# A change to a kernel

A Trainium2 kernel in raw Bass. Each change is traced through the code before it is run; then its result is given, and at the end why.

## The inputs

From the reference program:

~~~python
kernel_name = 'mk_gnn_resnorm_d1_gnn_r64_a62aba'
_drawn_inputs = setup_inputs
def setup_inputs(seed: int=0):
    np.random.seed(seed)
    _w = jnp.asarray
    def _rec_inputs():
        import jax
        import jax.numpy as jnp
        _gk = jax.random.key(seed)
        x = -0.0003713 + 1 * jax.random.normal(jax.random.fold_in(_gk, 1), (100000, 128), jnp.float32)
        src = jax.random.randint(jax.random.fold_in(_gk, 2), (50000,), 0, 100000, jnp.int32)
        dst = jnp.minimum((100000 * jax.random.uniform(jax.random.fold_in(_gk, 3), (50000,)) ** 2.0).astype(jnp.int32), 99999)
        _o = jnp.argsort(dst, stable=True)
        src = src[_o]
        dst = dst[_o]
        edge_attr_64 = 0.000155561 + 1.00019 * jax.random.normal(jax.random.fold_in(_gk, 11), (50000, 64), jnp.float32)
        return (x, src, dst, edge_attr_64)
    x, src, dst, edge_attr_64 = _rec_inputs()
    def _L0_gnn_setup():
        import jax, jax.numpy as jnp
        import numpy as np
        N, E, D, ED = (100000, 9375, 128, 64)
        RMS_EPS = 1.1920929e-07
        DEG_POWER = 0.5
        key = jax.random.key(seed)
        ks = jax.random.split(key, 12)
        s = 0.05
        return {'x': jax.random.normal(ks[0], (N, D), jnp.float32), 'edge_index': jax.random.randint(ks[1], (2, E), 0, N, jnp.int32), 'edge_attr': jax.random.normal(ks[2], (E, ED), jnp.float32), 'W1n': jax.random.normal(ks[3], (D, D), jnp.float32) * s, 'b1n': jnp.zeros((D,), jnp.float32), 'W2n': jax.random.normal(ks[4], (D, D), jnp.float32) * s, 'b2n': jnp.zeros((D,), jnp.float32), 'W1e': jax.random.normal(ks[5], (ED, D), jnp.float32) * s, 'b1e': jnp.zeros((D,), jnp.float32), 'W2e': jax.random.normal(ks[6], (D, D), jnp.float32) * s, 'b2e': jnp.zeros((D,), jnp.float32), 'gin_eps': jnp.float32(0.0), 'rms_w': jnp.ones((D,), jnp.float32)}
    _L0_gnn_all = _L0_gnn_setup()
    _L0_gnn_in = {k: v for k, v in _L0_gnn_all.items() if k in ('W1n', 'b1n', 'W2n', 'b2n', 'W1e', 'b1e', 'W2e', 'b2e', 'gin_eps', 'rms_w')}
    del _L0_gnn_all
    return {'x': x, 'src': src, 'dst': dst, 'edge_attr_64': edge_attr_64, 'L0_gnn_W1n': _L0_gnn_in['W1n'], 'L0_gnn_b1n': _L0_gnn_in['b1n'], 'L0_gnn_W2n': _L0_gnn_in['W2n'], 'L0_gnn_b2n': _L0_gnn_in['b2n'], 'L0_gnn_W1e': _L0_gnn_in['W1e'], 'L0_gnn_b1e': _L0_gnn_in['b1e'], 'L0_gnn_W2e': _L0_gnn_in['W2e'], 'L0_gnn_b2e': _L0_gnn_in['b2e'], 'L0_gnn_gin_eps': _L0_gnn_in['gin_eps'], 'L0_gnn_rms_w': _L0_gnn_in['rms_w']}
def setup_inputs(seed=0):
    import zlib
    import numpy as np
    out = dict(_drawn_inputs(seed))
    spreads = {'L0_gnn_b1n': (0.0, 0.413),
     'L0_gnn_b2n': (0.0, 0.1),
     'L0_gnn_b1e': (0.0, 2.0),
     'L0_gnn_b2e': (0.0, 2.0),
     'L0_gnn_rms_w': (1.0, 0.2)}
    factors = {'edge_attr_64': 6.833, 'L0_gnn_W1e': 6.826, 'L0_gnn_W2e': 5.415}
    for name, (base, spread) in spreads.items():
        noise = np.random.default_rng([zlib.crc32(name.encode()), seed]).standard_normal(out[name].shape)
        drawn = base * np.exp(spread * noise) if base else spread * noise
        out[name] = jnp.asarray(drawn.astype(out[name].dtype))
    for name, factor in factors.items():
        out[name] = (out[name] * factor).astype(out[name].dtype)
    return out
~~~

## The kernel

This version passes the check below. Parts that the changes do not touch are left out, as marked.

~~~python
import concourse.bass as bass
from concourse import mybir
from contextlib import ExitStack
class Count:
    def __init__(self, i, per, base, first=1):
        self.i, self.per, self.base, self.first = i, per, base, first
    def __add__(self, k):
        return Count(self.i, self.per, self.base + k, self.first)
    def __sub__(self, k):
        return Count(self.i, self.per, self.base - k, self.first)
    def __mul__(self, k):
        return Count(self.i, self.per * k, self.base * k, self.first)
    def __floordiv__(self, k):
        assert self.per % k == 0
        return Count(self.i, self.per // k, self.base // k, self.first)
    def value(self):
        return self.i * self.per + self.base if self.base >= 0 else self.i * self.per - -self.base
def build(nc, x, src, dst, edge_attr, W1n, b1n, W2n, b2n, W1e, b1e, W2e, b2e, gin_eps, rms_w, out):
    f32 = mybir.dt.float32
    bf16 = mybir.dt.bfloat16
    f16 = mybir.dt.float16
    i32 = mybir.dt.int32
    ALU = mybir.AluOpType
    ACT = mybir.ActivationFunctionType
    P = 128
    N, D = x.shape
    E, ED = edge_attr.shape
    RMS_EPS = 1.1920929e-07
    EPS_FLOOR = 1e-12
    LN_EPS = 1e-05
    TB = 4
    W = TB * P
    T = -(-E // P)
    BATCHES = -(-T // TB)
    BATCHES += BATCHES % 2
    CW = BATCHES * TB
    CH = -(-CW // P)
    LAST_P = E - (P - 1) * T
    FIN_B, FIN_J = (T - 1) // TB, (T - 1) % TB
    assert 0 < LAST_P < T and FIN_B == BATCHES - 1 and FIN_J < TB - 1
    NO_NODE = 2 * N
    XS = 32
    HQ = 4
    EA_TAIL = 14
    assert XS % HQ == 0 and (BATCHES - EA_TAIL) * TB <= LAST_P
    SKIP = 1000000.0
    BIG = 65536.0
    HIGH = -(-N // P)
    HIGH += HIGH % 2
    HCH = -(-HIGH // P)
    DIGIT = 2048
    assert E < 65504 and (N + P) * 2 < 2 ** 24
    NPP = N // P
    NREM = N - NPP * P
    BN = 16
    SPB = BN // TB
    BLOCKS = -(-(NPP + 1) // BN)
    LASTC = NPP - (BLOCKS - 1) * BN
    assert 0 < LASTC < BN
    STEPS = SPB * BLOCKS
    XR, AR = 4, 4
    RR, ZR = 4, 16
    OUT_LAG = 6
    agg_d = nc.dram_tensor("agg_scratch", (N + P, D), f32)
    high_d = nc.dram_tensor("src_high_scratch", (CH * P * P,), f16)
    agg_rows = agg_d[:, :]
    with ExitStack() as ctx:
        def sb(name, shape, dt=f32):
            return ctx.enter_context(nc.sbuf_tensor(name, shape, dt))
        def sem(name):
            return ctx.enter_context(nc.semaphore(name))
        def sems(name, n):
            return [sem(f"{name}{i}") for i in range(n)]
        ident = sb("ident", [P, P])
# ... lines 75 to 97 left out
        def sb(name, shape, dt=f32):
            return early.enter_context(nc.sbuf_tensor(name, shape, dt))
# ... lines 100 to 116 left out
        ds = sb("ds", [P, 2, TB])
# ... lines 118 to 143 left out
        def sb(name, shape, dt=f32):
            return counting.enter_context(nc.sbuf_tensor(name, shape, dt))
# ... lines 146 to 157 left out
        def sb(name, shape, dt=f32):
            return early.enter_context(nc.sbuf_tensor(name, shape, dt))
# ... lines 160 to 166 left out
        def sb(name, shape, dt=f32):
            return persistent.enter_context(nc.sbuf_tensor(name, shape, dt))
        res = sb("res", [P, RR, TB, D])
        xn = sb("xn", [P, XR, BN, D])
        on = sb("on", [P, 2, BN, D])
        ag = sb("ag", [P, AR, BN, D])
# ... lines 173 to 176 left out
        squares = sb("squares", [P, 4, TB, D])
        ssq = sb("ssq", [P, 4, BN])
        rms = sb("rms", [P, 4, TB])
        stats = sb("stats", [P, 2, BN, 6])
        mean2 = sb("mean2", [P, 2, BN])
        apart2 = sb("apart2", [P, 2, BN])
        within = sb("within", [P, 2, BN])
        between = sb("between", [P, 2, BN])
        total = sb("total", [P, 2, BN])
        variance = sb("variance", [P, 2, BN])
        spread = sb("spread", [P, 2, BN])
        neg_mean = sb("neg_mean", [P, 4, BN])
        offset = sb("offset", [P, 4, BN])
        rstd = sb("rstd", [P, 4, BN])
        ps = [ctx.enter_context(nc.psum_tensor(f"bank{i}", [P, 512], f32)) for i in range(8)]
        pads_set = sem("pads_set")
# ... lines 193 to 215 left out
        cnt_ready = sem("cnt_ready")
        cnt_turned = sem("cnt_turned")
        digits_ready = sem("digits_ready")
        ends_ready = sem("ends_ready")
        ends_turned = sem("ends_turned")
        lengths_ready = sem("lengths_ready")
        dd_ready = sem("dd_ready")
        dd_scaled = sem("dd_scaled")
        lists_ready = sem("lists_ready")
        ea_in = sems("ea_in", 2)
        xs_in = sems("xs_in", XS)
        highq_in = sems("highq_in", HQ)
        picks_ready = sem("picks_ready")
        counts_picked = sem("counts_picked")
        deg_picked = sem("deg_picked")
        deg_floored = sem("deg_floored")
        deg_ready = sem("deg_ready")
        ds_ready = sem("ds_ready")
        eaT_done = sem("eaT_done")
        eaT_ready = sem("eaT_ready")
        h_done = sem("h_done")
        h_ready = sem("h_ready")
        m_done = sem("m_done")
        msg_ready = sem("msg_ready")
        weighed = sem("weighed")
        summed = sem("summed")
        scaled_ready = sem("scaled_ready")
        scattered = sems("scattered", 2)
        fin_summed = sem("fin_summed")
        fin_scaled = sem("fin_scaled")
        fin_added = sem("fin_added")
        xn_in = sems("xn_in", XR)
        ag_in = sems("ag_in", AR)
        out_sent = sems("out_sent", 2)
        cT_done = sem("cT_done")
        cT_ready = sem("cT_ready")
        hn_done = sem("hn_done")
        hn_ready = sem("hn_ready")
        o_done = sem("o_done")
        w_set = sem("w_set")
        res_ready = sem("res_ready")
        ssq_ready = sem("ssq_ready")
        rms_ready = sem("rms_ready")
        xsc_ready = sem("xsc_ready")
        q_ready = sem("q_ready")
        z_ready = sem("z_ready")
        stats_ready = sem("stats_ready")
        parts_ready = sem("parts_ready")
        between_ready = sem("between_ready")
        total_ready = sem("total_ready")
        variance_ready = sem("variance_ready")
        mean_ready = sem("mean_ready")
        spread_ready = sem("spread_ready")
        rstd_ready = sem("rstd_ready")
        fin_ready = sem("fin_ready")
        fin_last = sem("fin_last")
        offset_ready = sem("offset_ready")
        sp_passed = sem("sp_passed")
        pool_passed = sem("pool_passed")
        pe_passed = sem("pe_passed")
        block = ctx.enter_context(nc.Block())
        def at(n):
            return n.value() if isinstance(n, Count) else n
        def need(eng, s, value):
            if isinstance(value, Count):
                assert value.per * value.first + value.base > 0
            if not (isinstance(value, int) and value <= 0):
                eng.wait_ge(s, at(value))
        def apart(eng, passed):
            eng.sem_inc(passed, 1)
        def run(eng, total, unroll, step, tail=0, head=1, peel=0, begin=0):
            rounds = total // unroll - peel
            for n in range(begin, head * unroll):
                step(n, n % unroll)
            with eng.Fori(head, rounds) as i:
                for u in range(unroll):
                    step(Count(i, unroll, u, head), u)
            for n in range(rounds * unroll, total + tail):
                step(n, n % unroll)
        def live(n, total):
            return not isinstance(n, int) or 0 <= n < total
        def block_loads(B, ring):
            return (B // ring + 1 + (isinstance(B, int) and B == BLOCKS - 1)) * 16
        def place(n, u):
            return n // SPB, (u // SPB) % XR, (u // SPB) % AR, (u % SPB) * TB
        ZERO_FIRST = 12
        ZERO_DMAS = BLOCKS + 2 if NPP % BN else BLOCKS + 1
        WEIGHTS = 8
        def ea_rows(b):
            return max(0, min(TB, LAST_P - b * TB))
        def ea_loaded(b):
            if isinstance(b, Count):
                return (b // 2 + 1) * 32
            return sum(32 if ea_rows(k) else 16 for k in range(b % 2, b + 1, 2))
        def plain(b):
            return min(TB, T - 1 - b * TB)
        x_main = x[0:NPP * P, :].rearrange("(p i) d -> p i d", p=P)
        ag_main = agg_d[0:NPP * P, :].rearrange("(p i) d -> p i d", p=P)
        out_main = out[0:NPP * P, :].rearrange("(p i) d -> p i d", p=P)
        @block.sync
        def _(sp):
# ... lines 317 to 323 left out
            def zero(first, last):
                for c in range(first * BN, min(last * BN, NPP), BN):
                    w = min(BN, NPP - c)
                    sp.dma_start(ag_main[:, c:c + w, :], zeros[:, 0:w, :]).then_inc(agg_zeroed, 16)
# ... lines 328 to 333 left out
            zero(0, ZERO_FIRST)
            sp.dma_start(agg_d[NPP * P:N, :], zeros[0:NREM, 0, :]).then_inc(agg_zeroed, 16)
            sp.dma_start(agg_d[N:N + P, :], zeros[:, 0, :]).then_inc(agg_zeroed, 16)
            sp.wait_ge(high_ready, 1)
            sp.dma_start(high_d[:].rearrange("(k p c) -> p k c", p=P, c=P), high_b[:, :, :]).then_inc(high_out, 16)
            sp.wait_ge(high_out, 16)
            def high_load(b, s):
                need(sp, picks_ready, b - HQ + 1)
                apart(sp, sp_passed)
                sp.dma_start(highq[:, s, :],
                             high_d[bass.ds(at(b * W), W)].rearrange("(o c) -> o c", o=1).partition_broadcast(P)
                             ).then_inc(highq_in[s], 16)
            ea_main = edge_attr[0:(P - 1) * T, :].rearrange("(p t) d -> p t d", t=T)
            def edge_loads(b, u):
# ... lines 348 to 358 left out
                else:
                    sp.dma_start(ea[0:P - 1, s, :, :], ea_main[:, bass.ds(at(b * TB), TB), :]).then_inc(ea_in[s], 16)
                    sp.dma_start(ea[P - 1:P, s, :, :],
                                 edge_attr[bass.ds(at(b * TB + (P - 1) * T), TB), :].rearrange("(o t) d -> o t d", o=1)
                                 ).then_inc(ea_in[s], 16)
            def edge_and_high_loads(b, u):
                edge_loads(b, u)
                if live(b + HQ, BATCHES):
                    high_load(b + HQ, u % HQ)
# ... lines 368 to 375 left out
            def load_block(tile, slot, whole, view, B, landed):
                if isinstance(B, int) and B == BLOCKS - 1:
                    sp.dma_start(tile[:, slot, 0:LASTC, :], view[:, B * BN:NPP, :]).then_inc(landed, 16)
                    sp.dma_start(tile[0:NREM, slot, LASTC, :], whole[NPP * P:N, :]).then_inc(landed, 16)
                else:
                    sp.dma_start(tile[:, slot, :, :], view[:, bass.ds(at(B * BN), BN), :]).then_inc(landed, 16)
            sp.wait_ge(msg_ready, BATCHES - EA_TAIL)
            for B in range(XR):
                load_block(xn, B, x, x_main, B, xn_in[B])
            sp.wait_ge(fin_added, 16)
            def node_block(B, u):
                if live(B, BLOCKS):
                    need(sp, cT_done, (B - AR + 1) * SPB)
                    load_block(ag, u % AR, agg_d, ag_main, B, ag_in[u % AR])
                    if not isinstance(B, int) or B >= XR:
                        sp.wait_ge(xsc_ready, at((B - XR + 1) * SPB))
                        load_block(xn, u % XR, x, x_main, B, xn_in[u % XR])
                C, o = B - OUT_LAG, (u - OUT_LAG) % 2
                if live(C, BLOCKS):
                    need(sp, fin_ready, (C + 1) * SPB)
                    need(sp, fin_last, (C + 1) * SPB)
                    if isinstance(C, int) and C == BLOCKS - 1:
                        sp.dma_start(out_main[:, C * BN:NPP, :], on[:, o, 0:LASTC, :]).then_inc(out_sent[o], 16)
                        sp.dma_start(out[NPP * P:N, :], on[0:NREM, o, LASTC, :]).then_inc(out_sent[o], 16)
                    else:
                        sp.dma_start(out_main[:, bass.ds(at(C * BN), BN), :], on[:, o, :, :]).then_inc(out_sent[o], 16)
            run(sp, BLOCKS, XR, node_block, tail=OUT_LAG, head=2)
            for o in range(2):
                blocks = len(range(o, BLOCKS, 2))
                sp.wait_ge(out_sent[o], 16 * (blocks + int((BLOCKS - 1) % 2 == o)))
        @block.gpsimd
        def _(pool):
            pool.memset(src_x[:, :], 0).then_inc(pads_set, 1)
            pool.memset(dst_x[:, :], NO_NODE).then_inc(pads_set, 1)
            pool.memset(ident[:, :], 0.0).then_inc(consts, 1)
            pool.memset(low_m[:, :], 1.0).then_inc(consts, 1)
            pool.memset(up_m[:, :], 1.0).then_inc(consts, 1)
            pool.iota(iota_i[:, :], pattern=[[1, HIGH]], base=0, channel_multiplier=0).then_inc(consts, 1)
            pool.wait_ge(consts, 3)
            pool.affine_select(out=ident[:, :], in_=ident[:, :], compare_op=ALU.not_equal, fill=1.0, base=0,
                               pattern=[[-1, P]], channel_multiplier=1).then_inc(ident_s, 1)
            pool.iota(high_i[:, :], pattern=[[P, HCH]], base=0, channel_multiplier=1).then_inc(consts, 1)
# ... lines 418 to 422 left out
                               pattern=[[1, P]], channel_multiplier=-1).then_inc(consts, 1)
            pool.memset(ones_b[:, :], 1.0).then_inc(consts, 1)
            def gather(t):
                b, j = t // TB, t % TB
                if b >= XS and j == 0:
                    pool.wait_ge(msg_ready, b - XS + 1)
                pool.indirect_dma_start(out=xs[:, b % XS, j, :], out_offset=None, in_=x,
                                        in_offset=bass.IndirectOffsetOnAxis(ap=src_x[:, t:t + 1], axis=0)
                                        ).then_inc(xs_in[b % XS], 16)
            def scatter(t):
                b, j = t // TB, t % TB
                pool.wait_ge(scaled_ready, t + 1)
                pool.indirect_dma_start(out=agg_rows,
                                        out_offset=bass.IndirectOffsetOnAxis(ap=sca_i[:, t:t + 1], axis=0),
                                        in_=scaled[:, b % 2, j, :], in_offset=None,
                                        bounds_check=N - 1, oob_is_err=False).then_inc(scattered[b % 2], 16)
            pool.wait_ge(src_in, 32)
            ahead = XS * TB
            for t in range(ahead):
                gather(t)
            pool.wait_ge(agg_zeroed, ZERO_DMAS * 16)
            pool.wait_ge(lists_ready, 1)
            for t in range(T - 1):
                scatter(t)
                if t % TB == TB - 1:
                    for g in range(ahead + t - TB + 1, min(ahead + t + 1, T)):
                        gather(g)
            for s in range(2):
                pool.wait_ge(scattered[s], 16 * sum(plain(b) for b in range(s, BATCHES, 2)))
            pool.wait_ge(fin_scaled, 1)
            pool.indirect_dma_start(out=agg_rows, out_offset=bass.IndirectOffsetOnAxis(ap=fin_i[:, 0:1], axis=0),
                                    in_=scaled[:, FIN_B % 2, FIN_J, :], in_offset=None, bounds_check=N + P - 1,
                                    oob_is_err=True, compute_op=ALU.add).then_inc(fin_added, 16)
            def node_step(n, u):
                m, s = n - 6, (u - 6) % 4
                if live(m, STEPS):
                    _, xsl, _, h = place(m, u - 6)
                    pool.wait_ge(rms_ready, at(m + 1))
                    need(pool, z_ready, m - 1)
                    apart(pool, pool_passed)
                    for j in range(TB):
                        last = pool.tensor_scalar(xsc[:, s % 2, j, :], xn[:, xsl, h + j, :], rms[:, s, j:j + 1], 1.0,
                                                  ALU.mult, ALU.mult)
                    last.then_inc(xsc_ready, 1)
                m, v = n - 18, (u - 18) % ZR
                if live(m, STEPS):
                    B, o, h = m // SPB, ((u - 18) // SPB) % 2, ((u - 18) % SPB) * TB
                    if h == 0:
                        pool.wait_ge(mean_ready, at(B + 1))
                        pool.wait_ge(rstd_ready, at(B + 1))
                        need(pool, out_sent[o], B // 2 * 16)
                        apart(pool, pool_passed)
                    for j in range(TB - 1):
                        last = pool.tensor_scalar(on[:, o, h + j, :], z[:, v, j, :],
                                                  neg_mean[:, v // SPB, h + j:h + j + 1],
                                                  rstd[:, v // SPB, h + j:h + j + 1], ALU.add, ALU.mult)
                    last.then_inc(fin_ready, 1)
            run(pool, STEPS, SPB * XR, node_step, tail=18, head=2)
        @block.scalar
        def _(act):
            act.wait_ge(pads_set, 2)
            act.dma_start(dst_x[0:P - 1, 1:T + 1], dst[0:(P - 1) * T].rearrange("(p t) -> p t", t=T)).then_inc(dst_in, 16)
            act.dma_start(dst_x[P - 1:P, 1:LAST_P + 1], dst[(P - 1) * T:E].rearrange("(o t) -> o t", o=1)
                          ).then_inc(dst_in, 16)
            act.dma_start(dst_x[1:P - 1, 0:1], dst[T - 1:T - 1 + (P - 2) * T].rearrange("(p t) -> p t", t=T)[:, 0:1],
                          allow_slow_non_contiguous=True).then_inc(dst_in, 16)
            act.dma_start(dst_x[P - 1:P, 0:1], dst[(P - 1) * T - 1:(P - 1) * T].rearrange("(o t) -> o t", o=1)
                          ).then_inc(dst_in, 16)
            act.dma_start(dst_x[0:P - 2, T + 1:T + 2], dst[T:T + (P - 2) * T].rearrange("(p t) -> p t", t=T)[:, 0:1],
                          allow_slow_non_contiguous=True).then_inc(dst_in, 16)
            act.dma_start(dst_x[P - 2:P - 1, T + 1:T + 2], dst[(P - 1) * T:(P - 1) * T + 1].rearrange("(o t) -> o t", o=1)
                          ).then_inc(dst_in, 16)
            act.wait_ge(consts, 4)
            act.activation(iota_h[:, :], iota_i[:, :], ACT.Copy).then_inc(iota_set, 1)
            act.wait_ge(dst_in, 6 * 16)
            act.activation(dst_f[:, :], dst_x[:, :], ACT.Copy).then_inc(dst_set, 1)
            act.wait_ge(src_parts, 1)
            act.activation(src_hi[:, :, :].rearrange("p k c -> p (k c)")[:, 0:CW], src_hi_i[:, :], ACT.Copy
                           ).then_inc(src_cols, 1)
            act.activation(src_lo[:, :], src_lo_i[:, :], ACT.Copy).then_inc(src_cols, 1)
            act.wait_ge(high_turned, 1)
            act.activation(high_b[:, :, :].rearrange("p k c -> p (k c)"), ps[2][:, :], ACT.Copy).then_inc(high_ready, 1)
            act.wait_ge(dst_cols, 1)
            act.wait_ge(iota_set, 1)
            def count_step(b, u):
                s = u % 2
                need(act, counted, b - 1)
                for j in range(TB):
                    act.activation(steps[:, s, j, :], iota_h[:, 0:P], ACT.Sign,
                                   bias=dst_step[:, bass.ds(at(b * TB + j), 1)]).then_inc(steps_ready, 1)
            run(act, BATCHES, 2, count_step)
            act.wait_ge(lengths_ready, 2)
            act.activation(dd[:, :], length[:, :], ACT.Sqrt).then_inc(dd_ready, 1)
            act.activation(fin_dd[:, :], fin_len[:, :], ACT.Sqrt).then_inc(dd_ready, 1)
            def edge_step(b, u):
# ... lines 518 to 522 left out
                if live(b - 1, BATCHES):
# ... lines 524 to 526 left out
                    for j in range(TB):
                        last = act.activation(ps[6 + r][:, j * P:(j + 1) * P], msg[:, r, j, :], ACT.Copy,
                                              scale=ds[:, r, j:j + 1])
                    last.then_inc(weighed, 1)
                if live(b, BATCHES):
                    act.wait_ge(deg_ready, at(b + 1))
                    act.activation(ds[:, s, :], deg[:, s, :], ACT.Sqrt).then_inc(ds_ready, 1)
                    act.wait_ge(h_done, at(b + 1))
                    need(act, m_done, b - 1)
                    act.activation(he[:, s, :], ps[3][:, :], ACT.Relu, bias=b1e_c[:, 0:1]).then_inc(h_ready, 1)
                if live(b - 1, BATCHES):
                    need(act, scattered[r], (b - 1) // 2 * 16 * TB)
                    for j in range(plain(b - 1) if isinstance(b, int) else TB):
                        t = (b - 1) * TB + j
                        act.wait_ge(summed, at(t + 1))
                        act.activation(scaled[:, r, j, :], sums[:, r, j, :], ACT.Copy, scale=dd[:, bass.ds(at(t), 1)]
                                       ).then_inc(scaled_ready, 1)
            act.wait_ge(dd_scaled, 1)
            run(act, BATCHES, 2, edge_step, tail=1, head=2, peel=1)
            act.wait_ge(fin_summed, 1)
            act.activation(scaled[:, FIN_B % 2, FIN_J, :], ps[2][:, 0:D], ACT.Copy, scale=fin_dd[:, 0:1]
                           ).then_inc(fin_scaled, 1)
            def node_step(n, u):
                k, c = (n - 16) // SPB, ((u - 16) // SPB) % 4
                if u % SPB == 0 and live(k, BLOCKS):
                    act.wait_ge(variance_ready, at(k + 1))
                    need(act, rstd_ready, k - 1)
                    act.activation(spread[:, c % 2, :], variance[:, c % 2, :], ACT.Sqrt, bias=ln_eps[:, 0:1],
                                   scale=1.0 / D).then_inc(spread_ready, 1)
                m, v, s = n - 6, (u - 6) % ZR, (u - 6) % 4
                if live(m, STEPS):
                    act.wait_ge(ssq_ready, at(m + 1))
                    need(act, xsc_ready, m - 3)
                    act.activation(rms[:, s, :], ssq[:, v // SPB, s * TB:s * TB + TB], ACT.Sqrt, bias=rms_eps[:, 0:1],
                                   scale=1.0 / D).then_inc(rms_ready, 1)
                m, s = n - 2, (u - 2) % 2
                if live(m, STEPS):
                    act.wait_ge(cT_done, at(m + 1))
                    need(act, hn_done, m - 1)
                    act.activation(cT[:, s, :], ps[s][:, :], ACT.Copy).then_inc(cT_ready, 1)
                m, s = n - 3, (u - 3) % 2
                if live(m, STEPS):
                    act.wait_ge(hn_done, at(m + 1))
                    need(act, o_done, m - 1)
                    act.activation(hn[:, s, :], ps[2 + s][:, :], ACT.Relu, bias=b1n_c[:, 0:1]).then_inc(hn_ready, 1)
                m, v, s = n - 5, (u - 5) % ZR, (u - 5) % 4
                if live(m, STEPS):
                    act.wait_ge(res_ready, at(m + 1))
                    if s == 0:
                        need(act, variance_ready, m // SPB - 3)
                    for j in range(TB):
                        last = act.activation(squares[:, s, j, :], res[:, s, j, :], ACT.Square,
                                              accum_out=ssq[:, v // SPB, s * TB + j:s * TB + j + 1])
                    last.then_inc(ssq_ready, 1)
                m, v = n - 20, (u - 20) % ZR
                if live(m, STEPS):
                    B, o, h = m // SPB, ((u - 20) // SPB) % 2, ((u - 20) % SPB) * TB + TB - 1
                    act.wait_ge(offset_ready, at(B + 1))
                    if h < TB:
                        need(act, out_sent[o], B // 2 * 16)
                    act.activation(on[:, o, h, :], z[:, v, TB - 1, :], ACT.Identity, bias=offset[:, v // SPB, h:h + 1],
                                   scale=rstd[:, v // SPB, h:h + 1]).then_inc(fin_last, 1)
            run(act, STEPS, SPB * XR, node_step, tail=20, head=2)
        @block.vector
        def _(dve):
            done = [0]
            def link(ins):
                done[0] += 1
                ins.then_inc(dchain, 1)
                dve.wait_ge(dchain, done[0])
# ... lines 597 to 607 left out
            dve.tensor_copy(dst_hi[:, 0:T], hi_i[:, :])
            dve.tensor_scalar(dst_step[:, 0:T], lo_i[:, :], -1.0, 0.5, ALU.mult, ALU.add).then_inc(dst_cols, 1)
            dve.wait_ge(src_in, 32)
            dve.tensor_scalar(src_hi_i[:, :], src_x[:, :], 7, None, ALU.arith_shift_right)
# ... lines 612 to 621 left out
            def count_step(b, u):
                s = u % 2
                need(dve, counted, b - 1)
                for j in range(TB):
                    dve.tensor_scalar(oh_hi[:, s, j, :], iota_h[:, :], dst_hi[:, bass.ds(at(b * TB + j), 1)], None,
                                      ALU.is_equal).then_inc(high_hot, 1)
# ... lines 628 to 635 left out
            def pick_column(s, q, c):
                return dve.tensor_scalar(picks[:, s, c, :], highq[:, q, :], high_no[:, c:c + 1], None, ALU.is_equal)
            def pick_columns(b):
                dve.wait_ge(highq_in[b % HQ], 16)
                for c in range(HCH):
                    last = pick_column(b % 2, b % HQ, c)
                last.then_inc(picks_ready, 1)
# ... lines 643 to 686 left out
            link(dve.tensor_tensor(fin_len[:, :], fin_len[:, :], start[:, T - 1:T], ALU.add))
            link(dve.tensor_scalar(fin_len[:, :], fin_len[:, :], -1.0, BIG + 1.0, ALU.mult, ALU.add))
            dve.reciprocal(fin_len[:, :], fin_len[:, :]).then_inc(lengths_ready, 1)
            dve.tensor_scalar(flag[:, 0:1], edge3[:, 0:1], 0.0, None, ALU.is_equal)
            dve.tensor_scalar(flag[:, 1:2], dst_f[:, T:T + 1], float(N), None, ALU.is_lt)
            link(dve.tensor_tensor(away[:, :], dst_f[:, T:T + 1], fin_no[:, :], ALU.subtract))
            link(dve.tensor_tensor(flag[:, 0:1], flag[:, 0:1], flag[:, 1:2], ALU.mult))
            link(dve.scalar_tensor_tensor(fin_f[:, :], away[:, :], flag[:, 0:1], fin_no[:, :], ALU.mult, ALU.add))
            dve.tensor_copy(fin_i[:, :], fin_f[:, :]).then_inc(lists_ready, 1)
            dve.wait_ge(wts_in, 16 * WEIGHTS)
            link(dve.tensor_scalar(eps1[:, :], eps1[:, :], 1.0, None, ALU.add))
            dve.tensor_scalar(eps_sign[:, :], eps1[:, :], 0.0, 2.0, ALU.is_ge, ALU.mult)
            link(dve.scalar_tensor_tensor(eps_abs[:, :], eps1[:, :], -1.0, eps1[:, :], ALU.mult, ALU.max))
            link(dve.tensor_scalar(eps_abs[:, :], eps_abs[:, :], EPS_FLOOR, None, ALU.max))
            link(dve.scalar_tensor_tensor(eps1[:, :], eps_sign[:, :], -1.0, eps_abs[:, :], ALU.add, ALU.mult))
            dve.tensor_scalar(w1n[:, :], w1n[:, :], eps1[:, 0:1], None, ALU.mult)
            link(dve.reciprocal(eps_inv[:, :], eps1[:, :]))
# ... lines 704 to 707 left out
            def degrees(b, s):
                dve.wait_ge(counts_picked, at(b + 1))
                need(dve, ds_ready, b - 1)
                for j in range(TB):
                    last = dve.scalar_tensor_tensor(picked[:, s, j, :], iota_h[:, 0:P],
                                                    src_lo[:, bass.ds(at(b * TB + j), 1)],
                                                    ps[s][:, j * P:(j + 1) * P], ALU.is_equal, ALU.mult,
                                                    accum_out=deg[:, s, j:j + 1])
# ... lines 716 to 720 left out
            def sum_tile(b, u, j):
                s, t = u % 2, b * TB + j
                if j == 0:
                    dve.wait_ge(weighed, at(b + 1))
                    need(dve, scaled_ready, (b - 1) * TB)
                need(dve, summed, t)
                dve.scalar_tensor_tensor(sums[:, s, j, :], sums[:, (s - (j == 0)) % 2, (j - 1) % TB, :],
                                         cont[:, bass.ds(at(t), 1)], ps[6 + s][:, j * P:(j + 1) * P],
                                         ALU.mult, ALU.add).then_inc(summed, 1)
            def edge_step(b, u):
                s, q = u % 2, (u + 2) % HQ
                more = live(b + 2, BATCHES)
                if more:
                    dve.wait_ge(highq_in[q], at(((b + 2) // HQ + 1) * 16))
                    need(dve, counts_picked, b + 1)
                for j in range(TB):
                    if more:
                        pick_column(s, q, j)
                    if live(b - 1, BATCHES) and not (isinstance(b, int) and (b - 1) * TB + j >= T):
                        sum_tile(b - 1, u - 1, j)
                if more:
                    pick_column(s, q, TB)
                if live(b, BATCHES):
                    short = 16 * (TB - 1 - FIN_J) if isinstance(b, int) and b == FIN_B else 0
                    dve.wait_ge(xs_in[u], at((b // XS + 1) * 16 * TB - short))
                    dve.wait_ge(m_done, at(b + 1))
                    need(dve, weighed, b - 1)
                    dve.tensor_tensor(msg[:, s, :, :].rearrange("p j d -> p (j d)"), ps[4 + s][:, :],
                                      xs[:, u, :, :].rearrange("p j d -> p (j d)"), ALU.add).then_inc(msg_ready, 1)
                if more:
                    pick_column(s, q, TB + 1)
                if live(b + 1, BATCHES):
                    degrees(b + 1, 1 - s)
                if more:
                    pick_column(s, q, HCH - 1).then_inc(picks_ready, 1)
            degrees(0, 0)
            run(dve, BATCHES, XS, edge_step, tail=1, peel=1)
            dve.tensor_copy(ps[6][:, :].rearrange("p (j d) -> p j d", d=D),
                            rms_b[:, :].unsqueeze(1).to_broadcast([P, TB, D])).then_inc(w_set, 1)
            dve.wait_ge(w_set, 1)
            def node_step(n, u):
                m, s = n - 4, (u - 4) % RR
                if live(m, STEPS):
                    _, xsl, _, h = place(m, u - 4)
                    dve.wait_ge(o_done, at(m + 1))
                    need(dve, ssq_ready, m - RR + 1)
                    need(dve, q_ready, m - RR + 1)
                    dve.tensor_tensor(res[:, s, :, :].rearrange("p j d -> p (j d)"), ps[4 + s % 2][:, :],
                                      xn[:, xsl, h:h + TB, :].rearrange("p j d -> p (j d)"),
                                      ALU.add).then_inc(res_ready, 1)
                k, c = (n - 12) // SPB, ((u - 12) // SPB) % 2
                if u % SPB == 0 and live(k, BLOCKS):
                    dve.wait_ge(stats_ready, at((k + 1) * SPB))
                    dve.tensor_tensor(apart2[:, c, :], stats[:, c, :, 1], stats[:, c, :, 4], ALU.subtract)
                    dve.tensor_tensor(within[:, c, :], stats[:, c, :, 2], stats[:, c, :, 5], ALU.add)
                    dve.tensor_tensor(mean2[:, c, :], stats[:, c, :, 1], stats[:, c, :, 4], ALU.add
                                      ).then_inc(parts_ready, 1)
                m, v = n - 8, (u - 8) % ZR
                if live(m, STEPS):
                    dve.wait_ge(z_ready, at(m + 1))
                    need(dve, parts_ready, m // SPB - 1)
                    for j in range(TB):
                        last = dve.bn_stats(stats[:, (v // SPB) % 2, (v % SPB) * TB + j, :], z[:, v, j, :])
                    last.then_inc(stats_ready, 1)
                m, s = n - 7, (u - 7) % RR
                if live(m, STEPS):
                    dve.wait_ge(res_ready, at(m + 1))
                    need(dve, z_ready, m)
                    dve.tensor_tensor(ps[7][:, :], res[:, s, :, :].rearrange("p j d -> p (j d)"), ps[6][:, :],
                                      ALU.mult).then_inc(q_ready, 1)
                k, c = (n - 13) // SPB, ((u - 13) // SPB) % 4
                if u % SPB == 1 and live(k, BLOCKS):
                    dve.wait_ge(parts_ready, at(k + 1))
                    dve.scalar_tensor_tensor(between[:, c % 2, :], apart2[:, c % 2, :], 32.0, apart2[:, c % 2, :],
                                             ALU.mult, ALU.mult).then_inc(between_ready, 1)
                    need(dve, fin_ready, (k - 3) * SPB)
                    dve.tensor_scalar(neg_mean[:, c, :], mean2[:, c % 2, :], -0.5, None, ALU.mult
                                      ).then_inc(mean_ready, 1)
                k, c = (n - 14) // SPB, ((u - 14) // SPB) % 2
                if u % SPB == 2 and live(k, BLOCKS):
                    dve.wait_ge(between_ready, at(k + 1))
                    dve.tensor_tensor(total[:, c, :], between[:, c, :], within[:, c, :], ALU.add
                                      ).then_inc(total_ready, 1)
                k, c = (n - 15) // SPB, ((u - 15) // SPB) % 4
                if u % SPB == 3 and live(k, BLOCKS):
                    dve.wait_ge(total_ready, at(k + 1))
                    need(dve, spread_ready, k - 1)
                    dve.scalar_tensor_tensor(variance[:, c % 2, :], ssq[:, c, :], LN_EPS, total[:, c % 2, :],
                                             ALU.mult, ALU.add).then_inc(variance_ready, 1)
                k, c = (n - 17) // SPB, ((u - 17) // SPB) % 4
                if u % SPB == 1 and live(k, BLOCKS):
                    dve.wait_ge(spread_ready, at(k + 1))
                    need(dve, fin_last, (k - 3) * SPB)
                    dve.reciprocal(rstd[:, c, :], spread[:, c % 2, :]).then_inc(rstd_ready, 1)
                k, c = (n - 18) // SPB, ((u - 18) // SPB) % 4
                if u % SPB == 2 and live(k, BLOCKS):
                    dve.wait_ge(rstd_ready, at(k + 1))
                    dve.tensor_tensor(offset[:, c, :], neg_mean[:, c, :], rstd[:, c, :], ALU.mult
                                      ).then_inc(offset_ready, 1)
                m, v = n - 7, (u - 7) % ZR
                if live(m, STEPS):
                    dve.wait_ge(xsc_ready, at(m + 1))
                    dve.wait_ge(q_ready, at(m + 1))
                    need(dve, fin_ready, m - ZR + 1)
                    need(dve, fin_last, m - ZR + 1)
                    dve.tensor_tensor(z[:, v, :, :].rearrange("p j d -> p (j d)"), ps[7][:, :],
                                      xsc[:, v % 2, :, :].rearrange("p j d -> p (j d)"), ALU.add).then_inc(z_ready, 1)
            run(dve, STEPS, SPB * XR, node_step, tail=18, head=2)
        @block.tensor
        def _(pe):
            pe.wait_ge(ident_s, 1)
            pe.wait_ge(src_cols, 1)
            for c in range(CH):
                last = pe.transpose(ps[2][:, c * P:(c + 1) * P], src_hi[:, c, :], ident[:, :])
            last.then_inc(high_turned, 1)
            pe.wait_ge(bias_split, 1)
            for k in range(2):
                last = pe.transpose(ps[7][0:3, k * D:(k + 1) * D], bias_t[:, k, :], ident[:, :])
            last.then_inc(bias_turned, 1)
            def count_step(b, u):
                s = u % 2
                for j in range(TB):
                    pe.wait_ge(high_hot, at(b * TB + j + 1))
                    pe.wait_ge(steps_ready, at(b * TB + j + 1))
                    first = isinstance(b, int) and b == 0 and j == 0
                    end = isinstance(b, int) and b == BATCHES - 1 and j == TB - 1
                    pe.matmul(ps[0][:, :], steps[:, s, j, :], oh_hi[:, s, j, 0:512], start=first, stop=end)
                    last = pe.matmul(ps[1][:, 0:HIGH - 512], steps[:, s, j, :], oh_hi[:, s, j, 512:HIGH],
                                     start=first, stop=end)
                last.then_inc(counted, 1)
            run(pe, BATCHES, 2, count_step, peel=1)
            pe.wait_ge(cnt_ready, 1)
            for c in range(HCH):
                last = pe.transpose(ps[4 + c // 4][:, (c % 4) * P:(c % 4 + 1) * P], cnt[:, c * P:(c + 1) * P],
                                    ident[:, :])
            last.then_inc(cnt_turned, 1)
            pe.wait_ge(wts_in, 16 * WEIGHTS)
            pe.wait_ge(digits_ready, 1)
            def pick_counts(b, s, j):
                if j == 0:
                    pe.wait_ge(picks_ready, at(b + 1))
                    need(pe, deg_picked, b - 1)
                for c in range(HCH):
                    for d in range(2):
                        last = pe.matmul(ps[s][:, j * P:(j + 1) * P], picks[:, s, c, j * P:(j + 1) * P],
                                         digits[:, d, c * P:(c + 1) * P], start=c + d == 0,
                                         stop=c == HCH - 1 and d == 1)
                if j == TB - 1:
                    last.then_inc(counts_picked, 1)
            def edge_step(b, u):
# ... lines 871 to 874 left out
                for j in range(TB):
                    last = pe.transpose(ps[2][0:ED, j * P:(j + 1) * P], ea[:, s, j, :], ident[:, :])
                last.then_inc(eaT_done, 1)
                if live(b + 1, BATCHES):
# ... lines 879 to 881 left out
                need(pe, h_ready, b)
                pe.matmul(ps[3][:, :], w1e[:, :], eaT[:, s, :], start=True, stop=True).then_inc(h_done, 1)
                if live(b + 1, BATCHES):
                    pick_counts(b + 1, 1 - s, 2)
                need(pe, msg_ready, b - 1)
                pe.matmul(ps[4 + s][:, :], ones_b[:, :], bias[:, 0, :, :].rearrange("p j d -> p (j d)"),
                          start=True, stop=False)
                pe.wait_ge(h_ready, at(b + 1))
                for j in range(TB):
                    last = pe.matmul(ps[4 + s][:, j * P:(j + 1) * P], he[:, s, j * P:(j + 1) * P], w2e[:, :],
                                     start=False, stop=j == TB - 1)
                last.then_inc(m_done, 1)
                if live(b + 1, BATCHES):
                    pick_counts(b + 1, 1 - s, 3)
            for j in range(TB):
                pick_counts(0, 0, j)
            pe.wait_ge(ends_ready, 1)
            for k in range(3):
                last = pe.transpose(ps[3][:, k * P:(k + 1) * P], rows_b[:, k, :], ident[:, :])
            last.then_inc(ends_turned, 1)
            pe.wait_ge(consts, 10)
            pe.wait_ge(bias_ready, 1)
            pe.wait_ge(lists_ready, 1)
            run(pe, BATCHES, 2, edge_step, peel=EA_TAIL // 2)
            pe.wait_ge(summed, T)
            pe.matmul(ps[2][:, 0:D], same[:, :], sums[:, FIN_B % 2, FIN_J, :], start=True, stop=True
                      ).then_inc(fin_summed, 1)
            def node_step(n, u):
                m, s = n - 4, (u - 4) % 2
                if live(m, STEPS):
                    need(pe, res_ready, m - 1)
                    pe.matmul(ps[4 + s][:, :], ones_b[:, :], bias[:, 1, :, :].rearrange("p j d -> p (j d)"),
                              start=True, stop=False)
                    pe.wait_ge(hn_ready, at(m + 1))
                    for j in range(TB):
                        last = pe.matmul(ps[4 + s][:, j * P:(j + 1) * P], hn[:, s, j * P:(j + 1) * P], w2n[:, :],
                                         start=False, stop=j == TB - 1)
                    last.then_inc(o_done, 1)
                m, s = n - 1, (u - 1) % 2
                if live(m, STEPS):
                    B, xsl, asl, h = place(m, u - 1)
                    pe.wait_ge(xn_in[xsl], at(block_loads(B, XR)))
                    need(pe, cT_ready, m - 1)
                    for j in range(TB):
                        pe.matmul(ps[s][:, j * P:(j + 1) * P], xn[:, xsl, h + j, :], ident[:, :], is_transpose=True,
                                  start=j == 0, stop=False)
                    pe.wait_ge(ag_in[asl], at(block_loads(B, AR)))
                    for j in range(TB):
                        last = pe.matmul(ps[s][:, j * P:(j + 1) * P], ag[:, asl, h + j, :], ident[:, :],
                                         is_transpose=True, start=False, stop=j == TB - 1)
                    last.then_inc(cT_done, 1)
                m, s = n - 2, (u - 2) % 2
                if live(m, STEPS):
                    pe.wait_ge(cT_ready, at(m + 1))
                    need(pe, hn_ready, m - 1)
                    pe.matmul(ps[2 + s][:, :], w1n[:, :], cT[:, s, :], start=True, stop=True).then_inc(hn_done, 1)
            run(pe, STEPS, SPB * XR, node_step, tail=4)
_INS = ['x', 'src', 'dst', 'edge_attr_64', 'L0_gnn_W1n', 'L0_gnn_b1n', 'L0_gnn_W2n', 'L0_gnn_b2n', 'L0_gnn_W1e',
        'L0_gnn_b1e', 'L0_gnn_W2e', 'L0_gnn_b2e', 'L0_gnn_gin_eps', 'L0_gnn_rms_w']
def kernel(**inputs):
    import numpy as _np
    import concourse.bacc as _bacc
    from concourse import mybir as _mybir
    from concourse.bass_utils import run_bass_kernel_spmd as _run
    nc = _bacc.Bacc("TRN2", target_bir_lowering=False, num_devices=1)
    arrays, args = {}, []
    for name in _INS:
        a = _np.asarray(inputs[name])
        a = _np.ascontiguousarray(a.reshape(a.shape or (1,)))
        arrays[f"in_{name}"] = a
        args.append(nc.dram_tensor(f"in_{name}", a.shape, _mybir.dt.from_np(a.dtype), kind="ExternalInput").ap())
    out = nc.dram_tensor("out_0", arrays["in_x"].shape, _mybir.dt.float32, kind="ExternalOutput").ap()
    build(nc, *args, out)
    r = _run(nc, [arrays], core_ids=[0])
    return r.results[0]["out_0"]
~~~

## The check

Each version is built for the chip and then run in the instruction-level simulator with its race detector on. The run must end, and the outputs must be finite and agree with the reference within bounds. A version can fail by a data race, a semaphore race, a deadlock, NaN or inf, wrong values, a read of memory that it has not written, or a refusal by the build. The simulator fills memory that was never written with NaN and refuses most reads of bytes that still belong to an earlier tile. The race detector takes semaphore waits and drains, with what follows from them, as order. Queue order serves between TensorE's matmuls and transposes, except in the row-tile case below; on another engine it does not order a compute instruction's write after an earlier compute instruction's read, whatever the distance. It also counts as data races, when nothing orders them, two engines on one PSUM bank and 32-partition quadrant, reads included; two matmuls from different row tiles of one tiling mode into one bank and quadrant; and two Pool instructions in which different Q7 cores both read or both write the same 16 partitions, the cores being counted from each operand's start partition. A wait on an engine's compute instruction covers its earlier compute instructions. Most reads of SBUF or PSUM bytes last written under another tensor's name are refused, padding included.

## Change 1, to the kernel above

~~~diff
--- before.py
+++ after.py
@@ -246,6 +246,7 @@
         fin_added = sem("fin_added")
         xn_in = sems("xn_in", XR)
         ag_in = sems("ag_in", AR)
+        sum_in = sems("sum_in", AR)
         out_sent = sems("out_sent", 2)
         cT_done = sem("cT_done")
         cT_ready = sem("cT_ready")
@@ -453,7 +454,21 @@
             pool.indirect_dma_start(out=agg_rows, out_offset=bass.IndirectOffsetOnAxis(ap=fin_i[:, 0:1], axis=0),
                                     in_=scaled[:, FIN_B % 2, FIN_J, :], in_offset=None, bounds_check=N + P - 1,
                                     oob_is_err=True, compute_op=ALU.add).then_inc(fin_added, 16)
+            def add_block(B, a):
+                if isinstance(B, int) and B == BLOCKS - 1:
+                    pool.wait_ge(ag_in[a], block_loads(B, AR))
+                    pool.dma_start(ag[:, a, 0:LASTC, :], x_main[:, B * BN:NPP, :], accum_op=ALU.add
+                                   ).then_inc(sum_in[a], 16)
+                    pool.dma_start(ag[0:NREM, a, LASTC, :], x[NPP * P:N, :], accum_op=ALU.add).then_inc(sum_in[a], 16)
+                else:
+                    pool.wait_ge(ag_in[a], at(block_loads(B, AR)))
+                    pool.dma_start(ag[:, a, :, :], x_main[:, bass.ds(at(B * BN), BN), :], accum_op=ALU.add
+                                   ).then_inc(sum_in[a], 16)
+            add_block(0, 0)
             def node_step(n, u):
+                B = n // SPB + 1
+                if u % SPB == 0 and live(B, BLOCKS):
+                    add_block(B, (u // SPB + 1) % AR)
                 m, s = n - 6, (u - 6) % 4
                 if live(m, STEPS):
                     _, xsl, _, h = place(m, u - 6)
@@ -477,7 +492,7 @@
                                                   neg_mean[:, v // SPB, h + j:h + j + 1],
                                                   rstd[:, v // SPB, h + j:h + j + 1], ALU.add, ALU.mult)
                     last.then_inc(fin_ready, 1)
-            run(pool, STEPS, SPB * XR, node_step, tail=18, head=2)
+            run(pool, STEPS, SPB * XR, node_step, tail=18, head=2, peel=1)
         @block.scalar
         def _(act):
             act.wait_ge(pads_set, 2)
@@ -761,7 +776,8 @@
             def node_step(n, u):
                 m, s = n - 4, (u - 4) % RR
                 if live(m, STEPS):
-                    _, xsl, _, h = place(m, u - 4)
+                    B, xsl, _, h = place(m, u - 4)
+                    dve.wait_ge(xn_in[xsl], at(block_loads(B, XR)))
                     dve.wait_ge(o_done, at(m + 1))
                     need(dve, ssq_ready, m - RR + 1)
                     need(dve, q_ready, m - RR + 1)
@@ -919,16 +935,12 @@
                     last.then_inc(o_done, 1)
                 m, s = n - 1, (u - 1) % 2
                 if live(m, STEPS):
-                    B, xsl, asl, h = place(m, u - 1)
-                    pe.wait_ge(xn_in[xsl], at(block_loads(B, XR)))
+                    B, _, asl, h = place(m, u - 1)
+                    pe.wait_ge(sum_in[asl], at(block_loads(B, AR)))
                     need(pe, cT_ready, m - 1)
                     for j in range(TB):
-                        pe.matmul(ps[s][:, j * P:(j + 1) * P], xn[:, xsl, h + j, :], ident[:, :], is_transpose=True,
-                                  start=j == 0, stop=False)
-                    pe.wait_ge(ag_in[asl], at(block_loads(B, AR)))
-                    for j in range(TB):
                         last = pe.matmul(ps[s][:, j * P:(j + 1) * P], ag[:, asl, h + j, :], ident[:, :],
-                                         is_transpose=True, start=False, stop=j == TB - 1)
+                                         is_transpose=True, start=j == 0, stop=j == TB - 1)
                     last.then_inc(cT_done, 1)
                 m, s = n - 2, (u - 2) % 2
                 if live(m, STEPS):
~~~

### Trace

1. The diff, in order.
 - Four new semaphores, `sum_in = sems("sum_in", AR)`.
 - Pool gains `add_block`: wait on `ag_in[a]`, then an accumulating DMA from `x` into `ag` slot `a`, incrementing `sum_in[a]`. The last block has two such DMAs. `add_block(0, 0)` runs before the loop, and `node_step` calls block `n // SPB + 1` when `u % SPB == 0`.
 - Pool's `run` gets `peel=1`.
 - DVE's `res` stage gains a wait on `xn_in[xsl]`.
 - PE drops the `xn` transposes and the waits on `xn_in` and `ag_in`. It waits on `sum_in[asl]` and transposes `ag` alone, with `start=j == 0`, `stop=j == TB - 1` on `ps[s]`.

2. Constants. N=100000 gives NPP=781, NREM=32, BLOCKS=ceil(782/16)=49, LASTC=781-768=13, SPB=4, STEPS=196. XR=AR=4. The last block is 48, in slot 0.

3. Does the Pool loop index blocks rightly? `run` unrolls by 16. With peel=1, rounds=12-1=11. Steps 0..31 are plain integers, the Fori covers i=2..10 (n=32..175), and n=176..213 are integers again.
 - At n=0, 4, 8, 12 the blocks are 1, 2, 3, 4 and the slots `(u // 4 + 1) % 4` are 1, 2, 3, 0.
 - In the loop, u=12 gives B=Count(i,4,4), slot 0, and block_loads = (i+1+1)*16. For i=5, B=24, 24//4+1=7, 112. They agree.
 - Block 48 comes at n=188, which is in the integer tail, so the branch for the short block is taken: u=12, slot 0, wait 16*(12+1+1)=224. With rounds 12, n=188 would have lain inside the Fori; the peel avoids that. At n=192, B=49 is not live.

4. Is the DMA legal? The Trainium skill's DMA page puts per-element accumulate on GpSimd's SWDGE only, and this DMA is issued from Pool. It is fp32 to fp32, so no cast. Destination `ag[:, a, :, :]` is SBUF with partitions in dim 0. Each row is 16*128=2048 contiguous elements, and no destination element is named twice. The short-block pair covers columns 0..12 on 128 partitions and column 13 on partitions 0..31, which are disjoint. The `accum_op` spelling is not used elsewhere in the printed code (`compute_op` belongs to the indirect form); it is unknown builder behaviour.

5. Is the accumulate ordered after the SP load into the same bytes? Pool waits for the full `ag_in[a]` count before issuing: block 0 at 16, block 4 at 32, block 48 at 224 (12 earlier loads of 16, plus 32). SP gives exactly these: `load_block` increments 16 per block and twice for block 48. That is the full-count wait that the skill's DMA page demands before an accumulate beside another access.

6. Is the slot reused safely? SP loads block B after `need(sp, cT_done, (B - AR + 1) * SPB)`. For B=4, cT_done>=4: PE's four steps of block 0 have finished. Each waited for sum_in[0]>=16, so the accumulate had landed, and Pool's wait on ag_in[0]>=16 had passed. The next increments of both semaphores for that slot therefore follow every wait on the previous value. At block 48 both DMAs are needed for 224 on `sum_in[0]`, and the waiter asks for the total. No wait can be met by a mixture.

7. PE's counts. PE's loop runs n=16..191 with m=n-1. At u=0, B=Count(i,4,-1): slot (-1//4)%4=3, block_loads = i*16. For i=1, m=15, B=3, slot 3, 16: right. Block 48 is first reached at m=192, n=193, an integer, so 224 is used.

8. PSUM flags. Into `ps[s]`, j=0 has start and clears the bits of the bank; j=1..3 write disjoint 128-column ranges where the bits are clear, so they overwrite. Formerly the second four transposes added agg onto x; now the sum is made in SBUF beforehand. These are fp32 transposes of `x + agg`, where `agg` is pre-scaled for `w1n` times `eps1`, so the value is the same. In block 48, columns 14..15 and the unused part of 13 hold block 44's sums: written, finite, under the name `ag`, and not stored to `out`.

9. What went with PE's `xn_in` wait? Two other readers of `xn` relied on it: DVE's `res` add and Pool's `xsc`.
 - DVE now waits itself. DVE's loop covers n=32..191, m=n-4; at u=0, base -4 gives B=4i-1, slot 3, threshold i*16, correct. Block 48 arrives at n=196 as an integer: 224.
 - Pool's `xsc` waits `rms_ready`, which follows `ssq_ready`, which follows `res_ready`, issued by DVE after that wait.
 - SP's reload of `xn` waits `xsc_ready` for block B-4, hence also after DVE's read. The same chain places the next `xn_in` increment after DVE's wait.

10. Can Pool's in-order wait close a cycle? At n=4(B-1) Pool blocks on block B's load. Pool has by then issued xsc count 4B-10 and fin count 4B-22.
 - SP needs, for ag block B, cT_done>=4(B-3); and to leave node_block(B-1), xsc_ready>=4B-16, fin_ready>=4B-24, fin_last>=4B-24. The first two Pool counts suffice.
 - fin_last 4B-24 needs ACT step 4B-5. That step also asks cT_done for m=4B-7, which lies in block B-2; its accumulate was issued at Pool step 4(B-3). Its `squares` need res m=4B-10, from DVE step 4B-6; the DVE step before it asks xsc count 4B-13, below 4B-10.
 - For B=24: Pool at n=92 has xsc 86 and fin 74; SP needs 80 and 72; ACT step 91 needs cT of m=89 in block 22, and DVE step 89 needs xsc 83. All are available.
 - At the start, block 0's load waits only for fin_added, already issued by Pool before `add_block(0, 0)`. In the tail, B=48 at n=188 obeys the same inequalities. No cycle closes.

11. Neighbours on Pool: each DMA is asynchronous after its wait, and the following `tensor_scalar` touches xn, xsc, z and on, never `ag`. `apart` is not called in `add_block`; the printed SP code likewise issues `load_block` after a dynamic wait without it, and nothing printed makes it an ordering requirement. Four semaphores are the only new allocation, and no SBUF is added.

12. Weighing. The riskiest access is the read-modify-write of `ag` between the SP load and PE's transpose. `pool.wait_ge(ag_in[a], ...)` closes the first side, `pe.wait_ge(sum_in[asl], ...)` the second, and `cT_done` closes the reuse. The lost xn wait is restored on DVE, and the distance arithmetic leaves no deadlock. The remaining doubt is the builder's acceptance of the accumulating DMA with a dynamic source. The forecast is a pass.

Verdict before the run: it passes the check (chance of passing: 86 in 100).

### Result

The version passed the check. It also gave the right result on a Trainium2 chip.

## Why change 1 passed

A near version deadlocked:

~~~text
DeadlockException: Deadlock detected!
simulate(): machine quiescent with 32 timeline(s) still parked — deadlock:
  core 0 I-12085: parked on SemWait { wait: SyncWait { sync_type: semaphore, id: 211, ant_name: Some("res_ready"), wait_mode: sem_ge_reg, wait_value: None, wait_reg: Some("PE_tmp_12025") }, receive_overhead_ns: 29 }
  core 0 I-3444: parked on SemWait { wait: SyncWait { sync_type: semaphore, id: 198, ant_name: Some("ag_in3"), wait_mode: sem_ge_imm, wait_value: Some(32), wait_reg: None }, receive_overhead_ns: 8 }
[cut]
~~~

From that version to this one:

~~~diff
--- before.py
+++ after.py
@@ -465,10 +465,9 @@
                     pool.dma_start(ag[:, a, :, :], x_main[:, bass.ds(at(B * BN), BN), :], accum_op=ALU.add
                                    ).then_inc(sum_in[a], 16)
-            for B in range(2):
-                add_block(B, B)
+            add_block(0, 0)
             def node_step(n, u):
-                B = n // SPB + 2
+                B = n // SPB + 1
                 if u % SPB == 0 and live(B, BLOCKS):
-                    add_block(B, (u // SPB + 2) % AR)
+                    add_block(B, (u // SPB + 1) % AR)
                 m, s = n - 6, (u - 6) % 4
                 if live(m, STEPS):
~~~

The riskiest place is `pool.wait_ge(ag_in[a], ...)` inside Pool's in-order stream: Pool may wait only for a load that SP can reach without work Pool has yet to issue. SP loads block B in `node_block(B)`, after `node_block(B-1)` has waited for `fin_ready` >= 4B-24 (`C = B - OUT_LAG`).

With `B = n // SPB + 1`, Pool waits at n=4(B-1), having issued 4B-22 `fin_ready` increments, which is enough.

The near version used `n // SPB + 2`, so it waits at n=4(B-2) with 4B-26 issued, two short. The first live case is B=7: Pool stands at n=20 with 2, while SP in `node_block(6)` needs 4 for block 0. Slot 3 and threshold (7//4+1)*16=32 give the message's parked wait, `ag_in3` with value 32; only Pool waits on `ag_in` in this code. SP's own wait is in the cut part, so that link is likely; PE parked on `res_ready` fits as a follower. Here B=7 comes at n=24 with 6 issued.

The rule comes from the code: one engine's waits and later increments run in program order.

The data hazard is closed by `ag_in`, `sum_in` and `cT_done`, as the skill's DMA page asks for accumulating DMAs.

The trace in hindsight. Step 10 decided it: it recounted Pool's position, "xsc count 4B-10 and fin count 4B-22", against SP's 4B-24, and that margin of two is what the near version lost. Steps 5, 6 and 9 close the accumulate and the lost `xn_in` wait. The open doubt in steps 4 and 12, whether the builder takes `accum_op` with a dynamic source, is settled by the build and the chip run; so is the missing `apart` call in step 11, for this program. Step 8's scaling of `agg` for `w1n` times `eps1` rests partly on left-out lines.

To carry over. When a prefetch with a blocking wait is put into an engine's in-order stream, count at that wait what the engine has already issued against what the producing queue must see before it reaches the awaited load; one block more of lookahead can turn a margin into a cycle.
